# A change to a kernel

A Trainium2 kernel in raw Bass. Each change is traced through the code before it is run; then its result is given, and at the end why.

## The inputs

From the reference program:

~~~python
kernel_name = 'mk_gnn_ffn_d1_gnn_r8_0ffe34'
~~~

The reference program's inputs, by name, type and shape:

~~~text
x: float32 [6250, 256]
src: int32 [100000]
dst: int32 [100000]
L0_gnn_W: float32 [256, 256]
L0_gnn_att_src: float32 [8, 32]
L0_gnn_att_dst: float32 [8, 32]
L0_gnn_bias: float32 [256]
L0_gnn_ln_scale: float32 [256]
L0_gnn_ln_bias: float32 [256]
L0_ffn_W_gat: float32 [256, 16]
L0_ffn_att_src: float32 [4, 4]
L0_ffn_att_dst: float32 [4, 4]
L0_ffn_b_gat: float32 [16]
L0_ffn_ln_gamma: float32 [16]
L0_ffn_ln_beta: float32 [16]
L0_ffn_W1: float32 [4, 256, 512]
L0_ffn_b1: float32 [4, 512]
L0_ffn_W2: float32 [4, 512, 256]
L0_ffn_b2: float32 [4, 256]
L0_ffn_edge_index: int32 [2, 131072]
~~~

## The kernel

This version passes the check below. Parts that the changes do not touch are left out, as marked.

~~~python
import concourse.bass as bass
from concourse import mybir
from contextlib import ExitStack
N = 6250
T = 49
NP = T * 128
D = 256
BLK = 128
CH = 4
NSL = 4
SPREAD = 60.0
class Queue:
    def __init__(self, name, sem):
        self.name, self.sem, self.count, self.items, self.seen = name, sem, 0, [], {}
    def wait(self, *tokens):
        for tok in tokens:
            if tok is None:
                continue
            sem, value = tok
            if self.seen.get(id(sem), 0) >= value:
                continue
            self.seen[id(sem)] = value
            self.items.append(lambda eng, sem=sem, value=value: eng.wait_ge(sem, value))
    def do(self, fn, *waits):
        self.wait(*waits)
        self.count += 1
        self.items.append(lambda eng, fn=fn: fn(eng).then_inc(self.sem, 1))
        return (self.sem, self.count)
    def raw(self, fn, *waits):
        self.wait(*waits)
        self.items.append(lambda eng, fn=fn: fn(eng))
    def dma(self, fn, line, *waits):
        self.wait(*waits)
        line.count += 16
        self.items.append(lambda eng, fn=fn, sem=line.sem: fn(eng).then_inc(sem, 16))
        return (line.sem, line.count)
    def emit(self, eng):
        for item in self.items:
            item(eng)
class Line:
    def __init__(self, sem):
        self.sem, self.count = sem, 0
    def now(self):
        return (self.sem, self.count)
def build(nc, x_d, src_d, dst_d, W_d, as_d, ad_d, bias_d, lns_d, lnb_d, Wg_d, gas_d, gad_d, bg_d, gam_d, bet_d,
          W1_d, b1_d, W2_d, b2_d, ei_d, out_d, force=("unsorted",)):
    f32, i32, u32, i16, f16 = (mybir.dt.float32, mybir.dt.int32, mybir.dt.uint32, mybir.dt.int16, mybir.dt.float16)
    ALU = mybir.AluOpType
    ACT = mybir.ActivationFunctionType
    X = mybir.AxisListType.X
    ctx = ExitStack()
    with ctx:
        def sb(name, shape, dt=f32):
            return ctx.enter_context(nc.sbuf_tensor(name, shape, dt))
        def pb(name, shape, dt=f32):
            return ctx.enter_context(nc.psum_tensor(name, shape, dt))
        def sem(name):
            return ctx.enter_context(nc.semaphore(name))
        lines = []
        def line(name):
            lines.append(Line(sem(name)))
            return lines[-1]
        def queues(tag):
            return tuple(Queue(n, sem(f"q_{n}{tag}")) for n in ("dve", "act", "pe", "pool", "sp"))
        V, A, P, G, S = main = queues("")
        v, a, g, pe = nc.vector, nc.scalar, nc.gpsimd, nc.tensor
        ENG = {"dve": v, "act": a, "pe": pe, "pool": g, "sp": nc.sync}
        flags = sb("flags", [1, 16], i32)
        def when(index, ready, subs, ends):
            starts = [(q.sem, q.count) for q in main if q.count] + [ln.now() for ln in lines if ln.count and ln not in ends]
            finals = [(q.sem, q.count) for q in subs if q.count] + [ln.now() for ln in ends if ln.count]
            for mq, sq in zip(main, subs):
                taken, sq.items = sq.items, []
                def item(eng, taken=taken, name=sq.name):
                    reg = eng.alloc_register(f"flag{index}_{name}")
                    eng.wait_ge(*ready)
                    eng.load([reg], flags[0:1, index:index + 1])
                    with eng.If_ne(reg, 0):
                        for st in starts:
                            eng.wait_ge(*st)
                        for it in taken:
                            it(eng)
                        for fi in finals:
                            eng.wait_ge(*fi)
                    eng.free_register(reg)
                mq.items.append(item)
        class Graph:
            pass
        g1, g2 = Graph(), Graph()
        g1.n, g1.E, g1.J, g1.H, g1.C = 1, 100000, 782, 8, 32
        g2.n, g2.E, g2.J, g2.H, g2.C = 2, 131072, 1024, 4, 4
        for q in (g1, g2):
            q.F = q.H * q.C
            q.R = q.F + q.H
            q.NCH = -(-(-(-q.E // BLK) + T) // CH) * CH
            q.K = -(-q.NCH // BLK)
            q.table = nc.dram_tensor(f"table{q.n}", (NP, q.R), f32).ap()
            q.asrc = nc.dram_tensor(f"asrc{q.n}", (NP, q.H), f32).ap()
            q.tm_d = nc.dram_tensor(f"tm{q.n}", (2 * q.K * 128,), i16).ap()
            q.dl = sb(f"dl{q.n}", [128, q.NCH])
            q.tab = sb(f"tab{q.n}", [128, (T + 1) * 2 * q.H])
            q.tm = sb(f"tmr{q.n}", [1, 2 * q.K * 128], i16)
            q.cum = sb(f"cum{q.n}", [128, T])
            q.flagrow = sb(f"fr{q.n}", [1, 8])
        idx1f = sb("idx1", [128, 1664])
        g1.idx = idx1f[:, 0:g1.NCH].bitcast(u32)
        g2.idx = sb("idx2", [128, g2.NCH], u32)
        slots1 = nc.dram_tensor("slots1", (g1.NCH * BLK, 2), i32).ap()
        slots2 = nc.dram_tensor("slots2", (g2.NCH * BLK, 1), i32).ap()
        rowS_d = nc.dram_tensor("rowS", (g1.J, BLK), i32).ap()
        rowD_d = nc.dram_tensor("rowD", (g1.J, BLK), i32).ap()
        Y_d = nc.dram_tensor("Y", (NP, 4, D), f32).ap()
        big = sb("big", [128, (T + 1) * g1.R])
        x_f = sb("x_sb", [128, T * D])
        x_sb = x_f[:, :].rearrange("p (t d) -> p t d", d=D)
        acc1 = big[:, :].rearrange("p (t r) -> p t r", r=g1.R)
        acc2f = sb("acc2", [128, (T + 1) * g2.R])
        acc2 = acc2f[:, :].rearrange("p (t r) -> p t r", r=g2.R)
        xT = acc1
        early = sb("early", [128, 4608])
        def part(lo, n, dt=f32):
            ap = early[:, lo:lo + n]
            return ap if dt == f32 else ap.bitcast(dt)
        Wt = part(0, 512).rearrange("p (k d) -> p k d", k=2)
        attB = part(512, 512).rearrange("p (k d) -> p k d", k=2)
        fold = part(1024, 512).rearrange("p (k d) -> p k d", k=2)
        xn = part(1536, 512).rearrange("p (k d) -> p k d", k=2)
        xTb = part(2048, 512).rearrange("p (s k n) -> p s k n", s=2, k=2)
        hrow = part(2560, 528).rearrange("p (s r) -> p s r", s=2)
        Wx1 = part(3088, 544).rearrange("p (k d) -> p k d", k=2)
        biasB, lnsB, lnbB = part(3632, 256), part(3888, 256), part(4144, 256)
        Wx2 = sb("Wx2", [128, 2, 24])
        gatB = sb("gatB", [128, 2, 16])
        gB = sb("gB", [128, 3, 16])
        b2B = sb("b2B", [128, 4, D])
        b1c = sb("b1c", [128, 4, 4])
        iota = sb("iota", [128, 128])
        ident = sb("ident", [128, 128])
        tri = sb("tri", [128, 128])
        ones = sb("ones", [128, 128])
        pidx = sb("pidx", [128, 9])
        rmask = sb("rmask", [128, 1])
        epsc = sb("epsc", [128, 1])
        iota16 = sb("iota16", [128, g2.NCH], f16)
        cnt, tot, pre, nch, dd, off, junk = (sb(n, [128, T]) for n in ("cnt", "tot", "pre", "nch", "dd", "off", "junk"))
        nchi = sb("nchi", [128, T], i32)
        tcn = sb("tcn", [128, 9])
        t128 = sb("t128", [128, 9])
        tci = sb("tci", [128, 2, 9], i16)
        pair = sb("pair", [128, 9])
        pairu = sb("pairu", [128, 9], u32)
        small = sb("small", [128, 32])
        small4 = sb("small4", [128, 4 * T])
        PRE2 = 24
        pbank = [pb(f"pb{i}", [128, 512]) for i in range(8)]
        free = [None] * 8
        l_x, l_w, l_e1, l_e2 = (line(n) for n in ("l_x", "l_w", "l_e1", "l_e2"))
        def tmp(i, dt, n=1024):
            ap = big[:, i * 1024:i * 1024 + n]
            return ap.bitcast(dt) if dt != f32 else ap
        def xtmp(i, dt, n=1024):
            ap = x_f[:, i * 1024:i * 1024 + n]
            return ap.bitcast(dt) if dt != f32 else ap
# ... lines 164 to 168 left out
        for buf, ap, o in ((src1, src_d, 0), (dst1, dst_d, 0), (nxt1, dst_d, 1)):
# ... lines 170 to 172 left out
            S.dma(lambda e, buf=buf, ap=ap, o=o, n=n: e.dma_start(
                buf[127:128, 0:n], ap[o + 127 * J1:g1.E].rearrange("(p j) -> p j", p=1)), l_e1)
        edges1 = l_e1.now()
        t = V.do(lambda e: v.memset(x_sb[:, T - 1, :], 0.0))
        xv = x_d[0:48 * 128, :].rearrange("(t p) d -> p t d", p=128)
# ... lines 178 to 180 left out
        def load(dst, srcap, *waits):
            return S.dma(lambda e: e.dma_start(dst, srcap, allow_slow_non_contiguous=True), l_w, *waits)
# ... lines 183 to 194 left out
        load(gB[:, 2, :], bet_d.partition_broadcast(128))
        load(b2B[:, :, :].rearrange("p e d -> p (e d)"), b2_d.rearrange("e d -> (e d)").partition_broadcast(128))
        weights_in = load(b1c[:, :, :], b1_d.rearrange("e (f p) -> p e f", p=128))
        imp = dict(allow_small_or_imprecise_dtypes=True)
        t = G.do(lambda e: g.iota(iota[:, :], [[1, 128]], base=0, channel_multiplier=0, **imp))
# ... lines 200 to 209 left out
        def tiles_of(Vq, dstI, bI, bF, sc, ready, step=None):
            t = Vq.do(lambda e: v.tensor_scalar(bI, dstI, 7, None, ALU.logical_shift_right), ready)
            t = Vq.do(lambda e: v.tensor_copy(bF, bI), t)
            for b in range(T):
                t = Vq.do(lambda e, b=b: v.tensor_scalar(sc, bF, float(b), 0.0, ALU.is_equal, ALU.add,
                                                         accum_out=cnt[:, b:b + 1]), t)
                yield t
        def totals(Vq, Pq, ready, banks):
            t = Pq.do(lambda e: pe.matmul(pbank[banks[0]][:, 0:T], ones[:, :], cnt[:, :], start=True, stop=True), ready, consts,
                      free[banks[0]])
            t = Pq.do(lambda e: pe.matmul(pbank[banks[1]][:, 0:T], tri[:, :], cnt[:, :], start=True, stop=True), free[banks[1]])
            t = Vq.do(lambda e: v.tensor_copy(tot[:, :], pbank[banks[0]][:, 0:T]), t)
            return Vq.do(lambda e: v.tensor_copy(pre[:, :], pbank[banks[1]][:, 0:T]), t)
        def prefix(Vq, cum, n, ready):
            return Vq.do(lambda e: v.tensor_tensor_scan(cum, ones[:, 0:T], n, 0.0, ALU.mult, ALU.add), ready, consts)
        def shift7(Vq, out, in_, add, ready):
            t = Vq.do(lambda e: v.tensor_scalar(nchi[:, :], in_, float(add), None, ALU.add), ready)
            t = Vq.do(lambda e: v.tensor_scalar(nchi[:, :], nchi[:, :], 7, None, ALU.arith_shift_right), t)
            return Vq.do(lambda e: v.tensor_copy(out, nchi[:, :]), t)
        def padded_chunks(Vq, cum, ready):
            t = shift7(Vq, nch[:, :], tot[:, :], 127, ready)
            return prefix(Vq, cum, nch[:, :], t)
        def offsets(Vq, cum, ready):
            t = Vq.do(lambda e: v.tensor_tensor(off[:, :], cum, nch[:, :], ALU.subtract), ready)
            t = Vq.do(lambda e: v.tensor_scalar(off[:, :], off[:, :], 128.0, -1.0, ALU.mult, ALU.add), t)
            return Vq.do(lambda e: v.tensor_tensor(off[:, :], off[:, :], pre[:, :], ALU.add), t)
        def tile_map(q, Vq, Sq, tag, ready):
# ... lines 237 to 241 left out
            K = q.K
            Vq.do(lambda e: v.tensor_scalar(tci[:, 0, 0:K], tcn[:, 0:K], float(q.R), None, ALU.mult), t)
            t = Vq.do(lambda e: v.tensor_scalar(tci[:, 1, 0:K], tcn[:, 0:K], float(2 * q.H), None, ALU.mult))
            for w in range(2):
                for k in range(K):
                    Sq.dma(lambda e, w=w, k=k: e.dma_start(
                        q.tm_d[(w * K + k) * 128:(w * K + k + 1) * 128].rearrange("(p o) -> p o", o=1), tci[:, w, k:k + 1]), lt, t)
            Sq.dma(lambda e: e.dma_start(q.tm[:, :], q.tm_d.rearrange("(a n) -> a n", a=1)), ll, lt.now())
            return t, ll.now(), [lt, ll]
        def ranks(Vq, q, bF, mask, sc, pos, ready):
            J = q.J
            onesJ = ones[:, 0:1].broadcast_to([128, J])
            t = Vq.do(lambda e: v.memset(pos, float(2 ** 26)), ready)
            for b in range(T):
                t = Vq.do(lambda e, b=b: v.tensor_scalar(mask, bF, float(b), None, ALU.is_equal), t)
                yield t
                t = Vq.do(lambda e, b=b: v.tensor_tensor_scan(sc, onesJ, mask, off[:, b:b + 1], ALU.mult, ALU.add), t)
                yield t
                t = Vq.do(lambda e, b=b: v.copy_predicated(pos, mask, sc), t)
                yield t
        def run(gen):
            t = None
            for t in gen:
                pass
            return t
# ... lines 267 to 269 left out
        S.dma(lambda e: e.dma_start(rowD_d.rearrange("a b -> (a b)").rearrange("(p j) -> p j", p=128), dst1), l_row)
        rows_out = l_row.now()
        t = run(tiles_of(V, dst1, bI1, bF1, sc1, edges1))
        t = V.do(lambda e: v.scalar_tensor_tensor(sc1, dst1, 1.0, nxt1, ALU.mult, ALU.is_gt, accum_out=small[:, 0:1]), t)
# ... lines 274 to 296 left out
        for k in range(g1.K):
            for rb, rd in ((R1S, rowS_d), (R1D, rowD_d)):
                G.dma(lambda e, k=k, rb=rb, rd=rd: e.indirect_dma_start(
                    out=rb[:, k, :], out_offset=None, in_=rd,
                    in_offset=bass.IndirectOffsetOnAxis(ap=pairu[:, k:k + 1], axis=0)), l_blk, rows_out, t)
        blocks_in = l_blk.now()
        t = P.do(lambda e: pe.matmul(pbank[0][:, 64:65], ones[:, :], small[:, 0:1], start=True, stop=True), t)
        flag1 = V.do(lambda e: v.tensor_copy(flags[0:1, 0:1], pbank[0][0:1, 64:65]), t)
        if "unsorted" in force:
            flag1 = V.do(lambda e: v.memset(flags[0:1, 0:1], 1), flag1)
        free[0] = free[1] = flag1
        U = VU, AU, PU, GU, SU = queues("u")
# ... lines 309 to 318 left out
        payu = tmp(8, i32, 2 * 832).rearrange("p (n w) -> p n w", w=2)
        t = VU.do(lambda e: v.tensor_copy(payu[:, 0:J1, 0], src1), l_fu.now(), t)
        t = VU.do(lambda e: v.tensor_copy(payu[:, 0:J1, 1], dst1), t)
        for j in range(J1):
            GU.dma(lambda e, j=j: e.indirect_dma_start(
                out=slots1, out_offset=bass.IndirectOffsetOnAxis(ap=bI1.bitcast(u32)[:, j:j + 1], axis=0),
                in_=payu[:, j, :], in_offset=None, bounds_check=BLK * g1.NCH - 1, oob_is_err=False), l_su, t, l_fu.now())
        t, _, endu = tile_map(g1, VU, SU, "u", t)
        rawu = tmp(8, i32, 7 * 256).rearrange("p (k n w) -> p k n w", k=7, w=2)
        full = g1.NCH // 128
        SU.dma(lambda e: e.dma_start(rawu[:, 0:full, :, :].rearrange("p k n w -> p k (n w)"),
                                     slots1[0:full * 128 * 128, :].rearrange("(k p n) w -> p k (n w)", p=128, n=128)), l_ru,
               l_su.now())
        SU.dma(lambda e: e.dma_start(rawu[0:g1.NCH - full * 128, full, :, :].rearrange("p n w -> p (n w)"),
                                     slots1[full * 128 * 128:g1.NCH * 128, :].rearrange("(p n) w -> p (n w)", n=128)), l_ru,
               l_su.now())
        t = VU.do(lambda e: v.tensor_copy(R1S, rawu[:, :, :, 0]), l_ru.now(), t)
        VU.do(lambda e: v.tensor_copy(R1D, rawu[:, :, :, 1]), t)
        t = None
# ... lines 338 to 348 left out
        bst = sb("bst", [128, T, 6])
        mv1 = sb("mv1", [128, T, 2])
        rs1 = sb("rs1", [128, T])
        mv2 = sb("mv2", [128, T, 2])
        rs2 = sb("rs2", [128, T])
        nb1 = sb("nb1", [128, T])
        nb2 = sb("nb2", [128, T])
        asall = sb("asall", [128, T, 8])
        l_h = [line(f"l_h{i}") for i in range(2)]
        def stat(get, mv, i, ready):
            t = V.do(lambda e: v.bn_stats(bst[:, i, :], get), ready)
            return V.do(lambda e: v.bn_aggr(mv[:, i, :], bst[:, i, :]), t)
        def rstd(mv, rs, nb, lo, hi, ready):
            r = A.do(lambda e: a.activation(rs[:, lo:hi], mv[:, lo:hi, 1], ACT.Sqrt, bias=epsc[:, :]), ready, consts)
            t = V.do(lambda e: v.reciprocal(rs[:, lo:hi], rs[:, lo:hi]), r)
            if nb is None:
                return t
            return V.do(lambda e: v.scalar_tensor_tensor(nb[:, lo:hi], mv[:, lo:hi, 0], -1.0, rs[:, lo:hi], ALU.mult, ALU.mult), t)
        fst = {"tT": {}, "tw": {}, "cp": {}, "hc": {}, "mm": {}}
        def features(q, Wx, keep_T, i, rs, nb, ready, n0):
            M = q.F + 2 * q.H
            s = i % 2
            tT, tw, cp, hcp, mm = (fst[k] for k in ("tT", "tw", "cp", "hc", "mm"))
            n = n0 + i
            va = A.do(lambda e: a.activation(xn[:, s, :], x_sb[:, i, :], ACT.Identity, scale=rs[:, i:i + 1], bias=nb[:, i:i + 1]),
                      ready, tT.get(n - 2))
            for k in range(2):
                tT[n] = P.do(lambda e, k=k: pe.transpose(pbank[s][:, k * 128:k * 128 + 128], xn[:, s, k * 128:k * 128 + 128],
                                                         ident[:, :]), va, cp.get(n - 2, free[s]))
            dst = xT[:, i, 0:256].rearrange("p (k n) -> p k n", k=2) if keep_T else xTb[:, s, :, :]
            cp[n] = V.do(lambda e: v.tensor_copy(dst, pbank[s][:, 0:256].rearrange("p (k n) -> p k n", k=2)), tT[n], mm.get(n - 2))
            for k in range(2):
                mm[n] = P.do(lambda e, k=k: pe.matmul(pbank[2 + s][:, 0:M], dst[:, k, :], Wx[:, k, :], start=k == 0,
                                                      stop=k == 1), cp[n], folded, tw.get(n - 2, free[2 + s]))
            hc = A.do(lambda e: a.copy(hrow[:, s, 0:q.R], pbank[2 + s][:, 0:q.R]), mm[n], hcp.get(n - 2))
            if keep_T:
                V.do(lambda e: v.tensor_copy(acc2[:, i, :], pbank[2 + s][:, 0:q.R]), hc)
            else:
                V.do(lambda e: v.tensor_copy(asall[:, i, 0:q.H], pbank[2 + s][:, q.F:q.R]), hc)
            tw[n] = V.do(lambda e: v.tensor_copy(q.tab[:, 2 * q.H * i:2 * q.H * i + q.H], pbank[2 + s][:, q.R:q.R + q.H]))
            hcp[n] = S.dma(lambda e: e.dma_start(q.table[128 * i:128 * i + 128, :], hrow[:, s, 0:q.R]), l_h[s], hc)
            q.table_in = [hcp[n], hcp.get(n - 1)]
            return tw[n]
        def peaks(q, last, index):
            H = q.H
            b = 4
            t = V.do(lambda e: v.tensor_reduce(small[:, 0:H], asall[:, :, 0:H].rearrange("p t h -> p h t"), X, ALU.max), last)
            t = V.do(lambda e: v.tensor_reduce(small[:, H:2 * H], asall[:, :, 0:H].rearrange("p t h -> p h t"), X, ALU.min), t)
            t = V.do(lambda e: v.tensor_scalar(small[:, H:2 * H], small[:, H:2 * H], -1.0, None, ALU.mult), t)
            t = P.do(lambda e: pe.transpose(pbank[b][0:2 * H, 0:128], small[:, 0:2 * H], ident[:, :]), t, free[b])
            t = V.do(lambda e: v.tensor_reduce(small[0:2 * H, 16:17], pbank[b][0:2 * H, 0:128], X, ALU.max), t)
            t = V.do(lambda e: v.tensor_scalar(small[0:2 * H, 0:2 * H], ident[0:2 * H, 0:2 * H], small[0:2 * H, 16:17], None,
                                               ALU.mult), t)
            t = P.do(lambda e: pe.matmul(pbank[b][:, 128:128 + 2 * H], ones[0:2 * H, :], small[0:2 * H, 0:2 * H], start=True,
                                         stop=True), t)
            peak = t = V.do(lambda e: v.tensor_copy(q.peak[:, :], pbank[b][:, 128:128 + 2 * H]), t)
            t = V.do(lambda e: v.tensor_tensor(q.flagrow[:, 0:H], q.peak[0:1, 0:H], q.peak[0:1, H:2 * H], ALU.add), t)
            t = V.do(lambda e: v.tensor_reduce(small[0:1, 20:21], q.flagrow[:, 0:H], X, ALU.max), t)
            t = V.do(lambda e: v.tensor_scalar(flags[0:1, index:index + 1], small[0:1, 20:21], SPREAD, None, ALU.is_gt), t)
            if "spread" in force:
                t = V.do(lambda e: v.memset(flags[0:1, index:index + 1], 1), t)
            free[b] = t
            return peak, t
        def shift_table(q, ready, own):
            H = q.H
            tabv = q.tab[:, 0:T * 2 * H].rearrange("p (t w) -> p t w", t=T)
            peak, flag = peaks(q, ready, q.n)
            t = V.do(lambda e: v.tensor_copy(tabv[:, :, H:2 * H], q.peak[:, 0:H].unsqueeze(1).broadcast_to([128, T, H])), flag)
            t = V.do(lambda e: v.memset(q.tab[:, T * 2 * H:(T + 1) * 2 * H], 0.0), t)
            q.pending = (flag, own)
            return t
        def finish_shift(q):
            H = q.H
            tabv = q.tab[:, 0:T * 2 * H].rearrange("p (t w) -> p t w", t=T)
            t = V.do(lambda e: v.tensor_tensor(tabv[:, :, H:2 * H], tabv[:, :, H:2 * H], tabv[:, :, 0:H], ALU.add),
                     (V.sem, V.count))
            return V.do(lambda e: v.scalar_tensor_tensor(tabv[:, :, H:2 * H], tabv[:, :, H:2 * H], 0.2,
                                                         tabv[:, :, H:2 * H], ALU.mult, ALU.max), t)
        xs = {n: sem("x_" + n) for n in ("v", "p", "z", "m", "go_p", "end_p")}
        def true_peaks(q, ready):
            H, R = q.H, q.R
            flag, own = q.pending
            xd, xr = Sb[:, 0, 1, 0:1], Sb[:, 0, 1, 8:8 + H]
            rows = (big if q.n == 1 else early)[:, 0:q.NCH * H].rearrange("p (c h) -> p c h", h=H)
            Z = Sb[:, 1, 0, :]
            ZH = Gb[:, 1, :, :].rearrange("p c r -> p (c r)")[:, 0:H * 128].rearrange("p (h n) -> p h n", n=128)
            red = small[:, 0:H]
            tabv = q.tab[:, 0:T * 2 * H].rearrange("p (t w) -> p t w", t=T)
            W = queues(f"w{q.n}")
            l_ta, l_tg = line(f"l_ta{q.n}"), line(f"l_tg{q.n}")
            W[4].dma(lambda e: e.dma_start(q.asrc.rearrange("(t p) h -> p t h", p=128), asall[:, :, 0:H]), l_ta)
            for c in range(q.NCH):
                W[3].dma(lambda e, c=c: e.indirect_dma_start(
                    out=rows[:, c, :], out_offset=None, in_=q.asrc,
                    in_offset=bass.IndirectOffsetOnAxis(ap=q.idx[:, c:c + 1], axis=0)), l_tg, l_ta.now())
            when(q.n, ready, W, [l_ta, l_tg])
            def enter(eng):
                reg = eng.alloc_register(f"xf{q.n}")
                eng.load([reg], flags[0:1, q.n:q.n + 1])
                return reg
            def on_v(eng):
                reg = enter(eng)
                rt = eng.alloc_register(f"xt{q.n}")
                with eng.If_ne(reg, 0):
                    if own:
                        v.tensor_copy(tabv[:, :, H:2 * H], asall[:, :, 0:H]).then_inc(xs["m"], 1)
                    else:
                        v.memset(q.tab[:, :].rearrange("p (t w) -> p t w", w=2 * H)[:, :, H:2 * H], -1e30).then_inc(xs["m"], 1)
                    eng.wait_ge(xs["m"], 1)
                    eng.sem_clear(xs["m"])
                    with eng.Fori(0, q.NCH) as i:
                        iv = eng.snap(i, min_val=0, max_val=q.NCH - 1)
                        v.tensor_copy(xr, rows[:, bass.ds(iv, 1), :].rearrange("p c h -> p (c h)")).then_inc(xs["v"], 1)
                        v.tensor_copy(xd, q.dl[:, bass.ds(iv, 1)]).then_inc(xs["v"], 1)
                        eng.wait_ge(xs["v"], 2)
                        v.tensor_scalar(Z, iota[:, :], xd, None, ALU.is_equal).then_inc(xs["v"], 1)
                        eng.wait_ge(xs["v"], 3)
                        v.tensor_scalar(Z, Z, -1.0, 1e30, ALU.add, ALU.mult).then_inc(xs["v"], 1)
                        eng.wait_ge(xs["v"], 4)
                        v.tensor_tensor(ZH, Z.unsqueeze(1).broadcast_to([128, H, 128]),
                                        xr.unsqueeze(2).broadcast_to([128, H, 128]), ALU.add).then_inc(xs["v"], 1)
                        eng.wait_ge(xs["p"], H)
                        for w in range(H // 4):
                            v.tensor_reduce(red[:, 4 * w:4 * w + 4], pbank[w][:, :].rearrange("p (h n) -> p h n", n=128), X,
                                            ALU.max).then_inc(xs["z"], 1)
                        eng.wait_ge(xs["z"], H // 4)
                        eng.load([rt], q.tm[0:1, bass.ds(iv + q.K * 128, 1)])
                        o = q.tab[:, bass.ds(eng.snap(rt, min_val=0, max_val=T * 2 * H) + H, H)]
                        v.tensor_tensor(o, o, red, ALU.max).then_inc(xs["m"], 1)
                        eng.wait_ge(xs["m"], 1)
                        eng.wait_ge(xs["end_p"], 1)
                        for n in ("v", "p", "z", "m", "end_p"):
                            eng.sem_clear(xs[n])
                        eng.sem_inc(xs["go_p"], 1)
                eng.free_register(rt)
                eng.free_register(reg)
            def on_p(eng):
                reg = enter(eng)
                with eng.If_ne(reg, 0):
                    with eng.Fori(0, q.NCH) as i:
                        eng.wait_ge(xs["v"], 5)
                        for h in range(H):
                            pe.transpose(pbank[h // 4][:, 128 * (h % 4):128 * (h % 4) + 128], ZH[:, h, :],
                                         ident[:, :]).then_inc(xs["p"], 1)
                        eng.wait_ge(xs["p"], H)
                        eng.sem_inc(xs["end_p"], 1)
                        eng.wait_ge(xs["go_p"], 1)
                        eng.sem_clear(xs["go_p"])
                eng.free_register(reg)
            V.items.append(on_v)
            P.items.append(on_p)
        for q in (g1, g2):
            q.peak = sb(f"peak{q.n}", [128, 2 * q.H])
        Gb = sb("Gb", [128, NSL, CH, g1.R])
        Sb = sb("Sb", [128, NSL, CH, 128])
        STb = sb("STb", [128, 2, CH, 128])
        zb = sb("zb", [128, NSL, CH, 8])
        zc = sb("zc", [128, NSL, CH, 8])
        t = x_in
        for i in range(T):
            t = stat(x_sb[:, i, :], mv1, i, x_in)
        st1 = rstd(mv1, rs1, nb1, 0, T, t)
        for i in range(T):
            last = features(g1, Wx1, False, i, rs1, nb1, st1, 0)
        when(0, flag1, U, [l_fu, l_su, l_ru] + endu)
        tab1 = shift_table(g1, last, False)
        K1 = g1.K
        t = V.do(lambda e: v.tensor_scalar(t128[:, 0:K1], tcn[:, 0:K1], -128.0, None, ALU.mult), blocks_in)
        dF, sF, ok = tmp(3, f32, 896), tmp(4, f32, 896), tmp(5, f32, 896)
        dF3, sF3, ok3 = (z.rearrange("p (k n) -> p k n", n=128) for z in (dF, sF, ok))
        for k in range(K1):
# ... lines 520 to 537 left out
        zero1 = V.do(lambda e: v.memset(big[:, :], 0.0), ready1)
        g1.tab_in = tab1
        def edge_pass(q, accf, Gt, lg, start, idx_in, dl_in, banks, fill, lo, hi, Q, tag):
            V, A, P, G, S = Q
            H, C, R, F = q.H, q.C, q.R, q.F
# ... lines 543 to 547 left out
            def alloc(e, nm):
                regs[nm] = [e.alloc_register(f"{nm}{tag}_{k}") for k in range(8 if nm == "dvr" else 4)]
            def rel(e, nm):
                for r in regs[nm]:
                    e.free_register(r)
            P.raw(lambda e: alloc(e, "per"))
            V.raw(lambda e: alloc(e, "dvr"))
            def g_gather(i):
                s = i % NSL
                for k in range(CH):
                    c = i * CH + k
                    gat[i] = G.dma(lambda e, k=k, s=s, c=c: e.indirect_dma_start(
                        out=Gt[s][:, k, :], out_offset=None, in_=q.table,
                        in_offset=bass.IndirectOffsetOnAxis(ap=q.idx[:, c:c + 1], axis=0)),
                        lg[s], agg.get(i - NSL), idx_in, *q.table_in)
            def v_onehot(i):
                s = i % NSL
                sd[i] = V.do(lambda e: v.tensor_tensor(Sb[:, s, :, :], iota[:, :].unsqueeze(1).broadcast_to([128, CH, 128]),
                                                       q.dl[:, i * CH:i * CH + CH].unsqueeze(2).broadcast_to([128, CH, 128]),
                                                       ALU.is_equal), agg.get(i - NSL), dl_in)
            def p_transpose(i):
                s = i % NSL
                for k in range(CH):
                    trp[i] = P.do(lambda e, k=k: pe.transpose(pbank[bT][:, k * 128:k * 128 + 128], Sb[:, s, k, :], ident[:, :]),
                                  sd[i], stc.get(i - 1, free[bT]))
            def a_stcopy(i):
                s = i % 2
                stc[i] = A.do(lambda e: a.copy(STb[:, s, :, :].rearrange("p c n -> p (c n)"), pbank[bT][:, :]), trp[i],
                              adg.get(i - 2))
            def p_adst(i):
                s = i % 2
                P.raw(lambda e: e.load(regs["per"], q.tm[0:1, q.K * 128 + i * CH:q.K * 128 + i * CH + CH]), *q.tm_in)
                for k in range(CH):
                    adg[i] = P.do(lambda e, k=k: pe.matmul(
                        pbank[bD][:, k * 16:k * 16 + 2 * H], STb[:, s, k, :],
                        q.tab[:, bass.ds(e.snap(regs["per"][k], min_val=0, max_val=T * 2 * H), 2 * H)], start=True, stop=True),
                        stc[i], q.tab_in, z3.get(i - 1, free[bD]))
            def v_score(i):
                s = i % NSL
                pv = pbank[bD][:, 0:64].rearrange("p (c w) -> p c w", w=16)
                t = V.do(lambda e: v.tensor_tensor(ar[s], Gt[s][:, :, F:R], pv[:, :, 0:H], ALU.add), adg[i], gat[i])
                t = V.do(lambda e: v.scalar_tensor_tensor(ar[s], ar[s], 0.2, ar[s], ALU.mult, ALU.max), t)
                z3[i] = V.do(lambda e: v.tensor_tensor(zt[s], ar[s], pv[:, :, H:2 * H], ALU.subtract), t, wex.get(i - NSL))
            def a_exp(i):
                s = i % NSL
                wex[i] = A.do(lambda e: a.activation(Gt[s][:, :, F:R], zt[s], ACT.Exp), z3[i])
            def v_message(c):
                i, k = divmod(c, CH)
                s = i % NSL
                hv = Gt[s][:, k, 0:F].rearrange("p (h c) -> p h c", c=C)
                msg[c] = V.do(lambda e: v.tensor_tensor(hv, hv, Gt[s][:, k, F:R].unsqueeze(2).broadcast_to([128, H, C]),
                                                        ALU.mult), wex[i])
            def p_sum(c):
                i, k = divmod(c, CH)
                s, b = i % NSL, bA[c % len(bA)]
                agg[i] = sm[c] = P.do(lambda e: pe.matmul(pbank[b][:, 0:R], Sb[:, s, k, :], Gt[s][:, k, :], start=True, stop=True),
                                      msg[c], add.get(c - len(bA), free[b]))
            def v_add(c):
                i, k = divmod(c, CH)
                b, rg = bA[c % len(bA)], 4 * (i % 2)
                if k == 0:
                    V.raw(lambda e: e.load(regs["dvr"][rg:rg + 4], q.tm[0:1, c:c + CH]), *q.tm_in)
                def f(e):
                    o = accf[:, bass.ds(e.snap(regs["dvr"][rg + k], min_val=0, max_val=T * R), R)]
                    return v.tensor_tensor(o, o, pbank[b][:, 0:R], ALU.add)
                add[c] = V.do(f, sm[c], add.get(c - 1, start))
            LAG = len(bA) - 1
# ... lines 615 to 644 left out
        XP = 512
        JP = J2 - XP
# ... lines 647 to 651 left out
        NB = 3
        hiF, loF, laneF, winF = bF2, sc2, pos2, xtmp(0, f32)
        addr2 = g2.dl[:, 0:1024].bitcast(i32)
        l_f2, l_s2, l_r2 = line("l_f2"), line("l_s2"), line("l_r2")
        S.dma(lambda e: e.dma_start(src2, ei_d[0, :].rearrange("(p j) -> p j", j=J2)), l_e2, x_free)
        S.dma(lambda e: e.dma_start(dst2, ei_d[1, :].rearrange("(p j) -> p j", j=J2)), l_e2)
        edges2 = l_e2.now()
        st = {}
        def sort2():
# ... lines 661 to 702 left out
            for j in range(JP):
# ... lines 704 to 710 left out
                for w in range(2):
                    for b, c0, c1 in segs:
                        used[j] = P.do(lambda e, w=w, b=b, c0=c0, c1=c1, n=n, j=j: pe.matmul(
                            pbank[b][:, 0:c1 - c0], Av[n][:, w, :], Bv[n][:, c0:c1], start=(j == 0 and w == 0),
                            stop=(j == JP - 1 and w == 1)), ta, free[b] if j == 0 else None)
                yield
            for b in (5, 6, 7):
                free[b] = used[JP - 1]
            st["sorted"] = used[JP - 1]
        SECT = list(range(204, g2.NCH // CH, 8)) + [g2.NCH // CH]
        scat = {"j": JP}
        def scatter2(n):
            for _ in range(n):
                j = scat["j"]
                if j >= J2:
                    return
                scat["j"] += 1
                G.dma(lambda e, j=j: e.indirect_dma_start(
                    out=slots2, out_offset=bass.IndirectOffsetOnAxis(ap=addr2.bitcast(u32)[:, j:j + 1], axis=0),
                    in_=src2[:, j:j + 1], in_offset=None, bounds_check=BLK * NC2 - 1, oob_is_err=False),
                    l_s2, st["addr"], l_f2.now())
        filler = sort2()
        state = {"done": False}
        NG1 = g1.NCH // CH
        def fill1(i):
            if not state["done"]:
                try:
                    next(filler)
                except StopIteration:
                    state["done"] = True
            if "addr" in st:
                st["n"] = st.get("n", 0) + 1
                if st["n"] > 24 and st["n"] % 4 == 0:
                    scatter2(1)
        lg1 = [line(f"l_g{i}") for i in range(NSL)]
        Gt1 = [Gb[:, s, :, :] for s in range(NSL)]
        done1 = edge_pass(g1, big, Gt1, lg1, zero1, ready1, ready1, (0, 1, (2, 3, 4)), fill1, 0, NG1, main, "a")
        for _ in filler:
            pass
        scatter2(J2)
        xin2 = {}
        t = V.do(lambda e: v.memset(x_sb[:, T - 1, :], 0.0), st["sorted"])
        l_x2s = [line(f"l_x2_{k}") for k in range(5)]
        for k in range(4):
            xin2[k] = S.dma(lambda e, k=k: e.dma_start(x_sb[:, 12 * k:12 * k + 12, :], xv[:, 12 * k:12 * k + 12, :]), l_x2s[k],
                            st["sorted"], st["loF"], l_f2.now())
        xin2[4] = S.dma(lambda e: e.dma_start(x_sb[0:N - 48 * 128, 48, :], x_d[48 * 128:N, :]), l_x2s[4], t)
        rec = sb("rec", [128, T, 8])
        t = V.do(lambda e: v.tensor_scalar(rec[:, :, :], acc1[:, 0:T, 256:264], 1e-16, None, ALU.add), done1)
        rect = V.do(lambda e: v.reciprocal(rec[:, :, :], rec[:, :, :]), t)
        ue, us, sta = {}, {}, {}
        def fin_a(i):
            s = i % 2
            u = acc1[:, i, 0:256]
            uh = u.rearrange("p (h c) -> p h c", c=32)
            xa = A.do(lambda e: a.activation(xn[:, s, :], x_sb[:, i, :], ACT.Identity, scale=rs1[:, i:i + 1], bias=nb1[:, i:i + 1]),
                      xin2[i // 12], ue.get(i - 2))
            t1 = V.do(lambda e: v.tensor_tensor(uh, uh, rec[:, i, :].unsqueeze(2).broadcast_to([128, 8, 32]), ALU.mult), rect)
            t1 = V.do(lambda e: v.tensor_tensor(u, u, biasB, ALU.add), t1)
            t1 = V.do(lambda e: v.tensor_tensor(u, u, xn[:, s, :], ALU.add), t1, xa)
            ue[i] = A.do(lambda e: a.activation(fold[:, s, :], u, ACT.Exp), t1, us.get(i - 2))
        def fin_b(i):
            s = i % 2
            u = acc1[:, i, 0:256]
            t0 = V.do(lambda e: v.tensor_scalar(fold[:, s, :], fold[:, s, :], 1.0, -1.0, ALU.min, ALU.add), ue[i])
            us[i] = V.do(lambda e: v.scalar_tensor_tensor(u, u, 0.0, fold[:, s, :], ALU.max, ALU.add), t0)
            sta[i] = stat(u, mv2, i, us[i])
        for i in range(T + 1):
            if i < T:
                fin_a(i)
            if i:
                fin_b(i - 1)
        lnr = rstd(mv2, rs2, None, 0, T, sta[T - 1])
        mv3 = mv1
        rs3, nb3 = rs1, nb1
        BT = 13
        r3 = {}
        for i in range(T + BT):
            if i < T:
                u = acc1[:, i, 0:256]
                t = V.do(lambda e, i=i, u=u: v.tensor_scalar(u, u, mv2[:, i, 0:1], rs2[:, i:i + 1], ALU.subtract, ALU.mult), lnr)
                t = V.do(lambda e, u=u: v.tensor_tensor(u, u, lnsB, ALU.mult), t)
                t = V.do(lambda e, u=u: v.tensor_tensor(u, u, lnbB, ALU.add), t)
                t = V.do(lambda e, i=i, u=u: v.tensor_tensor(x_sb[:, i, :], x_sb[:, i, :], u, ALU.add), t)
                if i == T - 1:
                    t = V.do(lambda e: v.tensor_scalar(x_sb[:, T - 1, :], x_sb[:, T - 1, :], rmask[:, :], None, ALU.mult), t)
                t = stat(x_sb[:, i, :], mv3, i, t)
                if i % BT == BT - 1 or i == T - 1:
                    lo = i // BT * BT
                    r3[i // BT] = rstd(mv3, rs3, nb3, lo, i + 1, t)
            if i >= BT:
                last2 = features(g2, Wx2, True, i - BT, rs3, nb3, r3[(i - BT) // BT], 100)
        featdone = [last2, (P.sem, P.count), (A.sem, A.count), l_h[0].now(), l_h[1].now()]
        xTdone = (V.sem, V.count)
        rawS = idx1f[:, 0:NC2].bitcast(i32)
        rawP = Gb[:, :, :, :].rearrange("p s c r -> p (s c r)")[:, 0:NC2].bitcast(i32)
        raw2_in = S.dma(lambda e: e.dma_start(rawS, slots2.rearrange("(p c) o -> p (c o)", p=128)), l_r2, l_s2.now(), l_f2.now(),
                        done1)
        for b, c0, c1 in ((5, 0, 512), (6, 512, 1024), (7, 1024, NC2)):
            t = V.do(lambda e, b=b, c0=c0, c1=c1: v.tensor_scalar(rawP[:, c0:c1], pbank[b][:, 0:c1 - c0], 1024.0, None, ALU.mult),
                     st["sorted"], done1)
            free[b] = t
        t = V.do(lambda e: v.tensor_tensor(rawP, rawP, rawS, ALU.add), t, raw2_in)
        t2 = V.do(lambda e: v.tensor_scalar(rawS, rawP, 8191, None, ALU.bitwise_and), t)
        t = V.do(lambda e: v.tensor_scalar(rawP, rawP, 13, None, ALU.logical_shift_right), t)
        t2 = V.do(lambda e: v.tensor_scalar(g2.idx[:, :], rawS, -1.0, float(N), ALU.mult, ALU.add), t2)
        ready2 = V.do(lambda e: v.tensor_scalar(g2.dl[:, :], rawP, -1.0, 128.0, ALU.mult, ALU.add), t)
        t = V.do(lambda e: v.tensor_copy(asall[:, :, 0:4], acc2[:, 0:T, 16:20]), last2)
        shift_table(g2, t, True)
        true_peaks(g2, g2.pending[0])
        g2.tab_in = finish_shift(g2)
        tab2 = g2.tab[:, 0:T * 8].rearrange("p (t w) -> p t w", t=T)
        zo = small4[:, :].rearrange("p (t h) -> p t h", h=4)
        t = V.do(lambda e: v.tensor_tensor(zo, acc2[:, 0:T, 16:20], tab2[:, :, 0:4], ALU.add), g2.tab_in)
        t = V.do(lambda e: v.scalar_tensor_tensor(zo, zo, 0.2, zo, ALU.mult, ALU.max), t)
        t = V.do(lambda e: v.tensor_tensor(zo, zo, tab2[:, :, 4:8], ALU.subtract), t)
        t = A.do(lambda e: a.activation(acc2[:, 0:T, 16:20], zo, ACT.Exp), t)
        for h in range(4):
            tt = V.do(lambda e, h=h: v.tensor_tensor(acc2[:, 0:T, 4 * h:4 * h + 4], acc2[:, 0:T, 4 * h:4 * h + 4],
                                                     acc2[:, 0:T, 16 + h:17 + h].broadcast_to([128, T, 4]), ALU.mult), t)
        start2 = V.do(lambda e: v.memset(acc2[:, T, :], 0.0), tt)
        W1s = early[:, 0:2048].rearrange("p (w k f) -> p w k f", w=2, k=2)
        W2s = early[:, 2048:4096].rearrange("p (w f d) -> p w f d", w=2, f=4)
        Gt2 = [early[:, 4096 + 80 * s:4096 + 80 * s + 80].rearrange("p (c r) -> p c r", r=20) for s in range(NSL)]
        hh = Gb[:, :, :, :].rearrange("p s c r -> p (s c r)")[:, 0:4096].rearrange("p (s f n) -> p s f n", s=2, f=4)
        Yb = idx1f[:, 0:1536].rearrange("p (s t d) -> p s t d", s=3, t=2)
        l_w1 = [line(f"l_w1{i}") for i in range(2)]
        l_y = [line(f"l_y{i}") for i in range(3)]
        groups = [(4 * i, 4) for i in range(12)] + [(48, 1)]
        blk = [(ei, gi) for ei in range(4) for gi in range(13)]
        use1, use2, wl, gel, mm2 = {}, {}, {}, {}, {}
        ffn = {"n1": 0, "n2": 0, "ny": 0}
        def wload(ei):
            s = ei % 2
            S.dma(lambda e: e.dma_start(W1s[:, s, :, :], W1_d[ei].rearrange("(k p) f -> p k f", p=128)), l_w1[s],
                  use1.get(ei - 2), g2.tab_in, *featdone)
            wl[ei] = S.dma(lambda e: e.dma_start(W2s[:, s, :, :], W2_d[ei].rearrange("(f p) d -> p f d", p=128)), l_w1[s],
                           use2.get(ei - 2))
        def up(bi):
            ei, gi = blk[bi]
            t0, nt = groups[gi]
            s, w = bi % 2, ei % 2
            for f in range(4):
                b = 5 + ffn["n1"] % 2
                ffn["n1"] += 1
                for k in range(2):
                    p = P.do(lambda e, k=k, f=f, b=b: pe.matmul(
                        pbank[b][:, 0:nt * 128], W1s[:, w, k, f * 128:f * 128 + 128],
                        xT[:, t0:t0 + nt, k * 128:k * 128 + 128], start=k == 0, stop=k == 1), wl[ei], free[b], xTdone)
                    if nt == 4 and k == 0:
                        yield
                gel[(bi, f)] = free[b] = A.do(lambda e, f=f, b=b: a.activation(hh[:, s, f, 0:nt * 128], pbank[b][:, 0:nt * 128],
                                                                               ACT.Gelu, bias=b1c[:, ei, f:f + 1]),
                                              p, mm2.get(bi - 2), start2)
                use1[ei] = p
                yield
        yslot = {}
        def down(bi):
            ei, gi = blk[bi]
            t0, nt = groups[gi]
            s, w = bi % 2, ei % 2
            for j in range(nt):
                ti = t0 + j
                b = (4, 7)[ffn["n2"] % 2]
                ffn["n2"] += 1
                for f in range(4):
                    p = P.do(lambda e, f=f, b=b, j=j: pe.matmul(pbank[b][:, 0:D], hh[:, s, f, j * 128:j * 128 + 128],
                                                                W2s[:, w, f, :], start=f == 0, stop=f == 3),
                             gel[(bi, f)], free[b])
                mm2[bi] = use2[ei] = p
                sl = ffn["ny"] % 3
                free[b] = V.do(lambda e, b=b, sl=sl, j=j: v.tensor_tensor(Yb[:, sl, j % 2, :], pbank[b][:, 0:D], b2B[:, ei, :],
                                                                          ALU.add), p, yslot.get(sl))
                if j % 2 or nt == 1:
                    n = 1 if nt == 1 else 2
                    yslot[sl] = S.dma(lambda e, sl=sl, ti=ti, n=n: e.dma_start(
                        Y_d[(ti - n + 1) * 128:(ti + 1) * 128, ei, :].rearrange("(t p) d -> p t d", p=128), Yb[:, sl, 0:n, :]),
                        l_y[sl], free[b])
                    ffn["ny"] += 1
                yield
        def experts():
            wload(0)
            wload(1)
            yield from up(0)
            for bi in range(len(blk)):
                gens = [up(bi + 1)] if bi + 1 < len(blk) else []
                gens.append(down(bi))
                while gens:
                    for gn in list(gens):
                        try:
                            next(gn)
                            yield
                        except StopIteration:
                            gens.remove(gn)
                if blk[bi][1] == 12 and blk[bi][0] + 2 < 4:
                    wload(blk[bi][0] + 2)
        fgen = experts()
        fst2 = {"n": 0, "done": False}
        def fill2(i):
            fst2["n"] += 1
            if not fst2["done"]:
                try:
                    next(fgen)
                except StopIteration:
                    fst2["done"] = True
        for _ in range(PRE2):
            fill2(0)
        lg2 = [line(f"l_gg{i}") for i in range(NSL)]
        done2 = edge_pass(g2, acc2f, Gt2, lg2, start2, ready2, ready2, (0, 1, (2, 3)), fill2, 0, SECT[0], main, "b")
        for _ in fgen:
            pass
        Z = queues("z")
        lgz = [line(f"l_gz{i}") for i in range(NSL)]
        for n in range(len(SECT) - 1):
# ... lines 925 to 927 left out
            when(4 + n, st["tails"], Z, lgz)
        done2 = (V.sem, V.count)
        late = STb[:, :, :, :].rearrange("p s c n -> p (s c n)")
        late2 = Sb[:, :, :, :].rearrange("p s c n -> p (s c n)")
        hk = late[:, 0:784].rearrange("p (t c) -> p t c", t=T)
# ... lines 933 to 936 left out
        m1, ct = late2[:, 1372:1421], late2[:, 1421:1470]
        t = V.do(lambda e: v.tensor_scalar(r1, acc2[:, 0:T, 16:20], 1e-16, None, ALU.add), done2, (P.sem, P.count))
        t = V.do(lambda e: v.reciprocal(r1, r1), t)
        for h in range(4):
            tt = V.do(lambda e, h=h: v.tensor_tensor(hk[:, :, 4 * h:4 * h + 4], acc2[:, 0:T, 4 * h:4 * h + 4],
                                                     r1[:, :, h:h + 1].broadcast_to([128, T, 4]), ALU.mult), t)
        def bc16(ap):
            return ap.unsqueeze(1).broadcast_to([128, T, 16])
        def col(ap, n):
            return ap.unsqueeze(2).broadcast_to([128, T, n])
# ... lines 947 to 978 left out
        NY = 6
        Yr = big[:, 0:NY * 2048].rearrange("p (s t e d) -> p s t e d", s=NY, t=2, e=4)
        l_yr = [line(f"l_yr{i}") for i in range(NY)]
        l_o = line("l_o")
        ffn_end = (P.sem, P.count)
        ydone = [z.now() for z in l_y]
        con = {}
        def yload(n):
            s = n % NY
            k = 1 if n == 24 else 2
            con[("in", n)] = S.dma(lambda e: e.dma_start(Yr[:, s, 0:k, :, :].rearrange("p t e d -> p t (e d)"),
                                                         Y_d[256 * n:256 * n + 128 * k, :, :].rearrange("(t p) e d -> p t (e d)", p=128)),
                                   l_yr[s], con.get(("out", n - NY)), ffn_end, *ydone)
        for n in range(NY):
            yload(n)
        for n in range(25):
# ... lines 995 to 1003 left out
            if n < 24:
                S.dma(lambda e, n=n: e.dma_start(out_d[n * 256:n * 256 + 256, :].rearrange("(t p) d -> p t d", p=128),
                                                 x_sb[:, 2 * n:2 * n + 2, :]), l_o, t)
            else:
                S.dma(lambda e: e.dma_start(out_d[48 * 128:N, :], x_sb[0:N - 48 * 128, 48, :]), l_o, t)
            if n + NY < 25:
                yload(n + NY)
        S.wait(l_o.now())
        block = ctx.enter_context(nc.Block())
        @block.sync
        def _(e):
            S.emit(e)
        @block.scalar
        def _(e):
            A.emit(e)
        @block.vector
        def _(e):
            V.emit(e)
        @block.tensor
        def _(e):
            P.emit(e)
        @block.gpsimd
        def _(e):
            G.emit(e)
_INS = ['x', 'src', 'dst', 'L0_gnn_W', 'L0_gnn_att_src', 'L0_gnn_att_dst', 'L0_gnn_bias', 'L0_gnn_ln_scale',
        'L0_gnn_ln_bias', 'L0_ffn_W_gat', 'L0_ffn_att_src', 'L0_ffn_att_dst', 'L0_ffn_b_gat', 'L0_ffn_ln_gamma',
        'L0_ffn_ln_beta', 'L0_ffn_W1', 'L0_ffn_b1', 'L0_ffn_W2', 'L0_ffn_b2', 'L0_ffn_edge_index']
def kernel(**inputs):
# ... lines 1032 to 1037 left out
    for name in _INS:
        a = _np.ascontiguousarray(inputs[name])
        arrays[f"in_{name}_dram"] = a
        args.append(nc.dram_tensor(f"in_{name}_dram", a.shape, _mybir.dt.from_np(a.dtype), kind="ExternalInput").ap())
    args.append(nc.dram_tensor("out_0_dram", (N, D), _mybir.dt.float32, kind="ExternalOutput").ap())
# ... lines 1043 to 1046 left out
~~~

## The check

Each version is built for the chip and then run in the instruction-level simulator with its race detector on. The run must end, and the outputs must be finite and agree with the reference within bounds. A version can fail by a data race, a semaphore race, a deadlock, NaN or inf, wrong values, a read of memory that it has not written, or a refusal by the build. The simulator fills memory that was never written with NaN and refuses most reads of bytes that still belong to an earlier tile.

## Change 1, to the kernel above

~~~diff
--- before.py
+++ after.py
@@ -43,7 +43,7 @@
     def now(self):
         return (self.sem, self.count)
 def build(nc, x_d, src_d, dst_d, W_d, as_d, ad_d, bias_d, lns_d, lnb_d, Wg_d, gas_d, gad_d, bg_d, gam_d, bet_d,
-          W1_d, b1_d, W2_d, b2_d, ei_d, out_d, force=("unsorted",)):
+          W1_d, b1_d, W2_d, b2_d, ei_d, out_d, force=("spread",)):
     f32, i32, u32, i16, f16 = (mybir.dt.float32, mybir.dt.int32, mybir.dt.uint32, mybir.dt.int16, mybir.dt.float16)
     ALU = mybir.AluOpType
     ACT = mybir.ActivationFunctionType
@@ -56,7 +56,7 @@
             return ctx.enter_context(nc.psum_tensor(name, shape, dt))
         def sem(name):
             return ctx.enter_context(nc.semaphore(name))
-        lines = []
+        lines, conditional = [], []
         def line(name):
             lines.append(Line(sem(name)))
             return lines[-1]
@@ -67,7 +67,8 @@
         ENG = {"dve": v, "act": a, "pe": pe, "pool": g, "sp": nc.sync}
         flags = sb("flags", [1, 16], i32)
         def when(index, ready, subs, ends):
-            starts = [(q.sem, q.count) for q in main if q.count] + [ln.now() for ln in lines if ln.count and ln not in ends]
+            conditional.extend(ends)
+            starts = [(q.sem, q.count) for q in main if q.count] + [ln.now() for ln in lines if ln.count and ln not in conditional]
             finals = [(q.sem, q.count) for q in subs if q.count] + [ln.now() for ln in ends if ln.count]
             for mq, sq in zip(main, subs):
                 taken, sq.items = sq.items, []
~~~

### Trace

1. The diff, in order.
 - Signature: `force` goes from `("unsorted",)` to `("spread",)`. It touches `flags[0]` (no longer forced), and `flags[1]`/`flags[2]` through `peaks`.
 - `lines, conditional = [], []`: a Python list; no memory.
 - `when`: `conditional.extend(ends)`, and `starts` drops every line in `conditional`, not only those in the current `ends`. It touches the waits of later `when` blocks.

2. The third hunk. Could a later block wait on an increment that never comes? With `flags[0]` 0, `l_fu`, `l_su`, `l_ru` and `endu` are not incremented. `when(0, ...)` records them, so `when(1)`, `when(2)` and `when(4+n)` no longer list them. For repeated `lgz`, `ends` excluded them already. When the branch is taken, all five main engines wait `finals` inside it, so a later block needs no second wait. The printed hunk makes no deadlock.

3. `flags[0]`. Its value is now the descent count copied from `pbank[0][0:1, 64:65]`. Whichever branch the data chooses, `tile_map` and the block gathers were already built; their bodies are partly left out, so no claim on them.

4. "spread" in `peaks`: `v.memset(flags[0:1, index:index + 1], 1)` waits for the `is_gt` write, and `ready` is its token. So `true_peaks(g2, g2.pending[0])` is certain to enter its loop. The g1 call is not printed.

5. Handshake, g2, H=4, trip 0. V: copies raise `v` to 2, Z to 3, 4, ZH to 5. PE waits `v`>=5, four transposes into `pbank[0]` raise `p` to 4; PE waits for that and raises `end_p`. V reduces (`z`=1), takes the max (`m`=1), waits `end_p`, clears five semaphores, raises `go_p`. PE clears `go_p` before its next `end_p`, and V cannot raise `go_p` again earlier. Trips 538 and 1075 repeat it. Does any clear meet a live wait? No: PE has passed `v`, `p` before `end_p`. The loop is ordered in itself.

6. Values: a match gives 0 times 1e30, so xr survives exactly; a miss stays near -1e30, finite. g2 starts from the self scores (`own`). No inf arises here.

7. Memory of the g2 loop. NCH = 1024+49 = 1073 rounded up to 1076. `rows = ... early)[:, 0:q.NCH * H]` is early columns 0 to 4303, inside 4608. The old contents (`hrow`, `lnsB`, `xn`) are finished: `starts` holds V, A, P and `l_h`. ZH lies in `Gb[:,1]`, Z in `Sb`; later users on V follow the loop.

8. Who overwrites `early` next? `wload` writes columns 0 to 4095 but waits `g2.tab_in`, from `finish_shift`, a V instruction after the loop. That one closes.

9. The other writer: `Gt2 = [early[:, 4096 + 80 * s:4096 + 80 * s + 80]...` covers columns 4096 to 4415. `rows` for c = 1024 to 1075 lie at 4096 to 4303. Does the gather wait for V's loop? `g_gather` waits `agg.get(i - NSL), idx_in, *q.table_in`. For i = 0 to 3 `agg` is None. `idx_in` is `ready2`, the `g2.dl` write placed before `shift_table(g2, ...)`. `table_in` is the table store of `features`. None follows `on_v`.

10. The GPSIMD queue around it: its `when` item waits `ready`, issues the 1076 gathers, and waits `finals`, which are `l_ta` and `l_tg` only; `on_v` and `on_p` are appended to V and P alone. The next printed G work is `g_gather(0)` of pass "b". It can issue once the rows have landed, while V is at trip 0. V reads column 4096 at trip 1024 and 4300 at trip 1075. Slot 0 writes 4096 to 4175, slot 1 4176 to 4255, slot 2 4256 to 4335. The Trainium skill states in its architecture overview that engines run in parallel and synchronise only through semaphores; no semaphore joins this pair. The scheduling lines of `edge_pass` are partly left out, but the waits of the gather itself are printed.

11. The g1 analogue: ZH is `Gb[:,1]`, which is gather slot 1 of pass "a". Whether `ready1` follows the loop is in omitted lines; no claim.

12. Weighing: the handshake, the flags and the `starts` filter hold. The g2 gather writing `early` columns 4096 to 4303 against V's `tensor_copy(xr, rows...)` has no order, and the forced flag makes the loop run. Finite wrong maxima could follow, but the forecast is that the unordered accesses are reported first.

Verdict before the run: it fails with a data race (chance of passing: 8 in 100).

### Result

The version failed with a data race.

~~~text
RaceCondition: Single-core race (core 0)
WRITE(Gb) without proper synchronization with prior op WRITE(Gb) that updates l_g1 to 16, but this WRITE only waited on l_g1 >= 0. The prior op is SDMA packets on SWDGE queue 0 (qPoolDynamic) engines 0,1,2,3,4,5,6,7,8,9,10,11,12,13,14,15 (#850 on engine 0).
Prior Instruction I-65465 :  PL DMACopy out=[dt.float32@Gb_set+1056:[[4224, 128], [1, 264]]] in=[dt.float32@table1_set:[[264, 6272], [1, 264]], dt.uint32@idx1_set+4:[[1664, 128], [1, 1]], R[Pool_last_index_65463]] queue=qPoolDynamic mode=Copy oob_is_err=True cce_op=AluOpType.bypass single_packet=False ant_dge_precooked=False  update:S[l_g1]+=16
Current Instruction I-5727 : DVE TensorTensor wait:S[x_v]>=4 out=[dt.float32@Gb_set+1056:[[4224, 128], [1, 1024]]] in=[dt.float32@Sb_set+512:[[2048, 128], [0, 8], [1, 128]], dt.float32@Sb_set+136:[[2048, 128], [1, 8], [0, 128]]] op=AluOpType.add  update:S[x_v]++1
~~~

## Trying a fix

The prior op is a gather of `table1` into `Gb` at element 1056, counted on `l_g1`: slot 1 of pass "a", from `g_gather(1)`. The current op is the DVE add that writes `ZH`, the 1024 columns at the same offset (8 heads of 128), after `x_v` reached 4. The gather waits for `idx_in`, here `ready1`, and the table stores; neither evidently follows `on_v`. The forced flag from `force=("spread",)` makes the loop run. Step 11 left this pair open; steps 9 and 10 found the same gap for `Gt2` and `rows`. Gathers need a V token from after the loop. `start` is one: `start2` follows it in print, and `zero1` very likely does, since it clears the `big` that holds `rows`. Waiting in `g_gather` mends both passes.

~~~diff
--- before.py
+++ after.py
@@ -561,5 +561,5 @@
                         out=Gt[s][:, k, :], out_offset=None, in_=q.table,
                         in_offset=bass.IndirectOffsetOnAxis(ap=q.idx[:, c:c + 1], axis=0)),
-                        lg[s], agg.get(i - NSL), idx_in, *q.table_in)
+                        lg[s], agg.get(i - NSL), idx_in, start, *q.table_in)
             def v_onehot(i):
                 s = i % NSL
~~~

The gathers now start after `zero1` or `start2`, V instructions queued behind `on_v`; inside the loop V has already waited for PE's reads of `ZH` and its own reads of `rows`. Both tokens exist before their pass is built, so no cycle is expected. The conditional sections pass a `start` in left-out lines, probably an earlier token. A hidden fault may remain in the g1 loop, whose call is not printed, or in the values. Passing is more likely than not. Chance of passing: 75 in 100.

The patched version passed the check.

The run confirms that waiting for `start` in `g_gather` ends the reported pair; the patched version was not run on a chip. It cures the fault. That `zero1` follows the g1 loop was inferred across left-out lines, and the pass bears it out. No run tests the g2 pair alone. The patch gives up overlap: the first gathers wait for `zero1` or `start2` even when a flag leaves its loop out. "spread" stays forced.

## Why change 1 failed

The rule is in the Trainium skill's architecture overview: engines synchronise only through semaphores. For the first trips `agg.get(i - NSL)` is None, so the slot's own reuse wait does not hold the gather back. The result on a chip could be wrong too: `ZH` may overwrite gathered rows, or gathered rows may overwrite `ZH`. In the first kernel "spread" was not forced, so the loop ran only if the data exceeded `SPREAD`.

The trace in hindsight. The outcome is right, but through another pair. Step 10 decided it with g2's `rows` in `early` against `Gt2`. Step 11 named the place that the run reported and made "no claim", since `ready1` and the g1 call are left out; the result settles that doubt. Step 12 then put the g2 pair first, while the run stopped on the g1 pair.

The counts hold on recount: 1076 chunks, `rows` to column 4303, `Gt2` from 4096. What step 7 says of the users on V holds; `hh`, which ScalarE writes over the same bytes as `ZH`, waits for `start2`. The run of change 1 stopped before the g2 pair. The patched version closes that pair too: in pass "b" `start` is `start2`, which stands after the g2 loop on V.

To carry over. When a change makes a conditional loop run, check each scratch view it borrows against the other accesses of the same bytes, on every engine and by every DMA. Where a later gather writes bytes that the loop uses and its slot-reuse wait is still None, some other wait must order it after the loop's last use of those bytes.
